# A change to a kernel

A Trainium2 kernel in raw Bass. Each change is traced through the code before it is run; then its result is given, and at the end why.

## The inputs

From the reference program:

~~~python
kernel_name = 'mk_decoder_postln_d2_seqx_r4_166b43'
~~~

The reference program's inputs, by name, type and shape:

~~~text
x: float32 [4, 512, 256]
ctx_768: float32 [4, 1024, 192]
L0_attn_w_attn: float32 [768, 256]
L0_attn_b_attn: float32 [768]
L0_attn_w_proj: float32 [256, 256]
L0_attn_b_proj: float32 [256]
L0_xattn_Wq: float32 [256, 256]
L0_xattn_bq: float32 [256]
L0_xattn_Wk: float32 [256, 192]
L0_xattn_bk: float32 [256]
L0_xattn_Wv: float32 [256, 192]
L0_xattn_bv: float32 [256]
L0_xattn_Wo: float32 [256, 256]
L0_xattn_bo: float32 [256]
L0_ffn_norm_gamma: float32 [256]
L0_ffn_slot_norm_gamma: float32 [256]
L0_ffn_slot_embeds: float32 [8, 128, 256]
L0_ffn_w1: float32 [8, 256, 1024]
L0_ffn_b1: float32 [8, 1024]
L0_ffn_w2: float32 [8, 1024, 256]
L0_ffn_b2: float32 [8, 256]
L1_attn_w_qkv: float32 [256, 768]
L1_attn_w_o: float32 [256, 256]
L1_xattn_wq: float32 [256, 256]
L1_xattn_bq: float32 [256]
L1_xattn_wk: float32 [192, 256]
L1_xattn_bk: float32 [256]
L1_xattn_wv: float32 [192, 256]
L1_xattn_bv: float32 [256]
L1_xattn_wo: float32 [256, 256]
L1_xattn_bo: float32 [256]
L1_ffn_ln1_g: float32 [256]
L1_ffn_ln1_b: float32 [256]
L1_ffn_ln2_g: float32 [256]
L1_ffn_ln2_b: float32 [256]
L1_ffn_Wq: float32 [256, 256]
L1_ffn_bq: float32 [256]
L1_ffn_Wk: float32 [256, 256]
L1_ffn_bk: float32 [256]
L1_ffn_Wv: float32 [256, 256]
L1_ffn_bv: float32 [256]
L1_ffn_Wp: float32 [256, 256]
L1_ffn_bp: float32 [256]
L1_ffn_gate_W: float32 [256, 8]
L1_ffn_gate_b: float32 [8]
L1_ffn_exp_W1: float32 [8, 256, 1024]
L1_ffn_exp_b1: float32 [8, 1024]
L1_ffn_exp_W2: float32 [8, 1024, 256]
L1_ffn_exp_b2: float32 [8, 256]
~~~

## The kernel

This version passes the check below. Parts that the changes do not touch are left out, as marked.

~~~python
from contextlib import ExitStack, contextmanager
import concourse.bass as bass
from concourse import mybir
import numpy as np
F32 = mybir.dt.float32
F32R = mybir.dt.float32r
BF16 = mybir.dt.bfloat16
U32 = mybir.dt.uint32
ALU = mybir.AluOpType
ACT = mybir.ActivationFunctionType
AX_X = mybir.AxisListType.X
P = 128
BATCH, SEQ, D = 4, 512, 256
T = BATCH * SEQ
NT = T // P
QT = SEQ // P
# ... lines 17 to 22 stand in the diff
GROUPS = HEADS // GH
GD = GH * HD
NG = BATCH * GROUPS
EXPERTS, SLOTS, HID = 8, 128, 1024
HM = HID // P
TILES = 2 * T // P + EXPERTS - 1
BANK = 512
NEG_BIG = -1.0e30
LN_EPS = 1e-5
SHIFT_ROW = 96
SHIFT_END = SHIFT_ROW + 3
STACK = P
def wait_for(eng, sem, count):
    if isinstance(count, int) and count <= 0:
        return
    eng.wait_ge(sem, count)
class Core:
    def __init__(self, nc, ctx, args, out):
        self.nc, self.ctx, self.args, self.out = nc, ctx, args, out
        self.slot_stored = [ctx.enter_context(nc.semaphore(f"slot_stored{i}")) for i in range(8)]
        self.slot_count = [0] * 8
        self.psum = ctx.enter_context(nc.psum_tensor("psum", [P, 8, BANK], F32))
    def sem(self, name):
        sem = self.stage_ctx.enter_context(self.nc.semaphore(name))
        self.stage_sems.append(sem)
        return sem
    @contextmanager
    def stage(self):
        self.stage_sems = []
        with ExitStack() as self.stage_ctx:
            yield
            with self.nc.Block() as block:
                @block.gpsimd
                def _(pool):
                    for sem in self.stage_sems:
                        pool.sem_clear(sem)
    def keep(self, name, shape, dt=F32):
        return self.ctx.enter_context(self.nc.sbuf_tensor(name, shape, dt))
    def dram(self, name, shape, dt=F32):
        return self.nc.dram_tensor(name, shape, dt, kind="Internal").ap()
def staged(build_stage):
    def run(c, *args, **named):
        with c.stage():
            build_stage(c, *args, **named)
    return run
@staged
def stage_load(c):
    nc = c.nc
    c.x_tok = c.keep("x_tok", [P, NT, D])
    c.xT = c.keep("xT", [P, DK, T])
    c.rows = c.keep("rows", [P, NT, D])
    c.wo, c.bo = c.keep("wo", [P, DK, D]), c.keep("bo", [P, D])
    c.ident = c.keep("ident", [P, P])
    c.ident_bf = c.keep("ident_bf", [P, P], BF16)
    c.mask_qk = c.keep("mask_qk", [P, P], BF16)
    c.mask_kq = c.keep("mask_kq", [P, P], BF16)
    c.eps = c.keep("eps", [P, 1])
    c.early_shift = [c.keep(f"early_shift{i}", [P, GH * QT, 3], BF16) for i in range(EARLY)]
    loaded, filled, made = c.sem("x_loaded"), c.sem("const_filled"), c.sem("const_made")
    with nc.Block() as block:
        @block.sync
        def _(sp):
            sp.dma_start(c.x_tok[:, :, :], c.args["x"].rearrange("b (q p) d -> p (b q) d", p=P)).then_inc(loaded, 16)
            sp.wait_ge(loaded, 16)
        @block.gpsimd
        def _(pool):
            for t in (c.ident, c.ident_bf, c.mask_qk, c.mask_kq):
                pool.memset(t[:, :], 0.0).then_inc(filled, 1)
            pool.memset(c.eps[:, :], LN_EPS).then_inc(made, 1)
            pool.wait_ge(filled, 4)
            for t in (c.ident, c.ident_bf):
                pool.affine_select(out=t[:, :], in_=t[:, :], compare_op=ALU.not_equal, fill=1.0, base=0,
                                   pattern=[[-1, P]], channel_multiplier=1).then_inc(made, 1)
            pool.affine_select(out=c.mask_qk[:, :], in_=c.mask_qk[:, :], compare_op=ALU.is_ge, fill=NEG_BIG,
                               base=0, pattern=[[-1, P]], channel_multiplier=1).then_inc(made, 1)
            pool.affine_select(out=c.mask_kq[:, :], in_=c.mask_kq[:, :], compare_op=ALU.is_ge, fill=NEG_BIG,
                               base=0, pattern=[[1, P]], channel_multiplier=-1).then_inc(made, 1)
            pool.wait_ge(made, 5)
@staged
def stage_fetch(c, name, pairs):
# ... lines 103 to 110 left out
def stage_norm(c, name, src, tiles, layernorm=False, affine=None, rms=None, keep_tok=None, dstT=None, out=None):
    nc = c.nc
    with ExitStack() as ctx:
        def sb(n, shape, dt=F32):
            return ctx.enter_context(nc.sbuf_tensor(f"{name}_{n}", shape, dt))
# ... lines 116 to 130 left out
        with nc.Block() as block:
# ... lines 132 to 189 left out
            if dstT is not None:
                @block.tensor
                def _(pe):
# ... lines 193 to 196 left out
                    for t in range(0, tiles, QT):
                        for k in range(DK):
                            u = t // QT * DK + k
# ... lines 200 to 205 left out
            def _(act):
                squared = 0
                n = 0
                for _ in range(passes):
                    act.wait_ge(dve, 2 * tiles + n * (3 * tiles + 1))
                    act.activation(root[:, n, :], mean_var[:, n, :, 1], ACT.Sqrt, bias=c.eps[:, :]).then_inc(rooted, 1)
                    n += 1
                if rms:
                    if layernorm:
                        act.wait_ge(dve, 3 * tiles + 1)
                    for t in range(tiles):
                        if t >= 2:
                            act.wait_ge(evacuated, t - 1)
                        act.activation(squares[:, t % 2, :], src[:, t, :], ACT.Square,
                                       accum_out=root[:, n, t:t + 1]).then_inc(evacuated, 1)
                    act.wait_ge(evacuated, tiles)
                    act.activation(rstd[:, n, :], root[:, n, :], ACT.Sqrt).then_inc(evacuated, 1)
                    act.wait_ge(evacuated, tiles + 1)
                    act.activation(root[:, n, :], rstd[:, n, :], ACT.Copy).then_inc(rooted, 1)
                    squared = tiles + 1
                if dstT is not None:
                    for u in range(tiles // QT * DK):
                        act.wait_ge(turned, u + 1)
                        act.activation(dstT[:, u % DK, u // DK * SEQ:u // DK * SEQ + SEQ], c.psum[:, u % 8, :],
                                       ACT.Copy).then_inc(evacuated, 1)
                    act.wait_ge(evacuated, squared + tiles // QT * DK)
EARLY = 2
SHIFT_STEPS = 6
def max_units(keys, causal):
    return [(j, qt, k0, (qt + 1) * P if causal else BANK)
            for j in range(GH) for qt in range(QT) for k0 in range(0, keys, BANK)]
def load_stacks(sp, q, k, n, q_dram, k_dram, loaded):
    for blk, (qp, kp) in enumerate(((0, 0), (0, 1), (1, 0), (1, 1))):
        at = slice(HD * blk, HD * (blk + 1))
        sp.dma_start(q[at, :, :].bitcast(F32),
                     q_dram[qp, bass.ds(n * GD, GD), :].rearrange("(j d) t -> d j t", d=HD)).then_inc(loaded, 16)
        sp.dma_start(k[at, :, :].bitcast(F32),
                     k_dram[kp, bass.ds(n * GD, GD), :].rearrange("(j d) t -> d j t", d=HD)).then_inc(loaded, 16)
def shift_step(v, s_shift, at, k, max_parts, row_max, rest, shift):
    if k:
        v.wait_ge(s_shift, at + k)
    if k == 0:
        ins = v.tensor_reduce(row_max[:, :], max_parts[:, :].rearrange("p (u k) -> p u k", u=GH * QT),
                              axis=AX_X, op=ALU.max)
    elif k == 1:
        ins = v.tensor_scalar(shift[:, :, 0], row_max[:, :], -1.0, None, ALU.mult)
    elif k == 2:
        ins = v.scalar_tensor_tensor(rest[:, 0, :], row_max[:, :], -1.0, shift[:, :, 0], ALU.mult, ALU.subtract)
    elif k == 3:
        ins = v.tensor_copy(shift[:, :, 1], rest[:, 0, :])
    elif k == 4:
        ins = v.tensor_tensor(rest[:, 1, :], rest[:, 0, :], shift[:, :, 1], ALU.subtract)
    else:
        ins = v.tensor_copy(shift[:, :, 2], rest[:, 1, :])
    ins.then_inc(s_shift, 1)
@staged
def stage_between(c, name, front=None, layernorm=False, affine=None, rms=None, copy_to=None, rows_to=None,
                  project=None, context=None, early=None, out=None, prefetch=()):
    nc, a = c.nc, c.args
    with ExitStack() as ctx:
        def sb(n, shape, dt=F32):
            return ctx.enter_context(nc.sbuf_tensor(f"{name}_{n}", shape, dt))
        def sem(n):
            return c.sem(f"{name}_{n}")
        CHUNKS = NT // QT
        rows = rows_to if (affine or rms) else c.x_tok
        passes = (["plain"] if layernorm else []) + (["affine"] if affine else [])
        normed = bool(passes or rms)
        TURN_BANK, FRONT_BANK, JOB_BANK = 0, 2, 4
        HELD = 4 if front and front[0] == "combine" else 8
        if front and front[0] == "output":
            _, o_tok, biased_output = front
            oT = sb("oT", [P, 2, DK, P])
        if front and front[0] == "gather":
            _, share, place, results_dram = front
            gathered = sb("gathered", [P, NT, 2, D])
            got = [sem(f"got{t}") for t in range(NT)]
        if normed:
            stats, mean_var = sb("stats", [P, NT, 6]), sb("mean_var", [P, 2, NT, 2])
            root, rstd = sb("root", [P, 2, NT]), sb("rstd", [P, 2, NT])
# ... lines 286 to 292 stand in the diff
            for i, (w, b, dst) in enumerate(split):
                for m in range(DK):
                    jobs.append(("split", src, rows_of, tiles[i][0], tiles[i][1], dst, m, chunk * BANK, per))
            if values:
                for h in range(2):
                    jobs.append(("value", src, rows_of, tiles[-1][0], None, values[1], h, chunk * BANK, per))
# ... lines 299 to 329 stand in the diff
        JOB_BANKS = 3 if early else 4
        UNIT_BANKS = (2, 3, 7)
        unit_after = []
        if early:
            q_dram, k_dram, keys, causal = early
            units = max_units(keys, causal)
            U = len(units)
            first_job = jobs_before[CHUNKS - 2]
            unit_after = [first_job + w * (len(jobs) - first_job) // (EARLY * U) for w in range(EARLY * U)]
            qs = [sb(f"early_q{i}", [4 * HD, GH, SEQ], F32R) for i in range(EARLY)]
            ks = [sb(f"early_k{i}", [4 * HD, GH, keys], F32R) for i in range(EARLY)]
            max_parts = [sb(f"early_max{i}", [P, U]) for i in range(EARLY)]
            row_max, rest = sb("early_row_max", [P, GH * QT]), sb("early_rest", [P, 2, GH * QT])
# ... lines 343 to 349 stand in the diff
        turned, xT_ready = sem("turned"), sem("xT_ready")
        bank_full, head_done, bank_read = sem("bank_full"), sem("head_done"), sem("bank_read")
        stored, base = c.slot_stored, list(c.slot_count)
        halves, out_stored = sem("halves"), sem("out_stored")
        with nc.Block() as block:
            @block.sync
            def _(sp):
                for tile, ap in zip(coef, coefs):
                    sp.dma_start(tile[:, :], ap.partition_broadcast(P)).then_inc(coef_in, 16)
                for i, (dst, src, columns) in enumerate(w_loads):
                    sp.dma_start(dst, src, allow_slow_non_contiguous=columns).then_inc(w_in if i < w_own else ctx_in, 16)
                for dst, src, sem_of in prefetch:
                    sp.dma_start(dst, src).then_inc(sem_of, 16)
                for u, (kind, _, _, _, _, dst, part, first, per) in enumerate(jobs):
                    if early and u == jobs_before[1] + 4:
                        for x in range(jobs_before[1]):
                            sp.wait_ge(stored[x % HELD], base[x % HELD] + 16 * (x // HELD + 1))
                        for i in range(EARLY):
                            load_stacks(sp, qs[i], ks[i], i, q_dram, k_dram, s_qk[i])
                    sp.wait_ge(bank_read, u + 1)
                    b, at = first // per, first % per
                    if kind == "split":
                        row = b * D + part * P
                        sp.dma_start(dst[:, row:row + P, at:at + BANK].rearrange("a p t -> p a t"),
                                     held[:, u % HELD, :, :]).then_inc(stored[u % HELD], 16)
                    else:
                        kt = at // P + 2 * part
                        sp.dma_start(dst[b * GROUPS:(b + 1) * GROUPS, :, kt:kt + 2, :].rearrange("g p t d -> p g (t d)"),
                                     held[:, u % HELD, 0, :].rearrange("p (g m) -> p g m", g=GROUPS)
                                     ).then_inc(stored[u % HELD], 16)
                if out is not None:
                    for n in range(CHUNKS):
                        sp.wait_ge(rows_ready, QT * (n + 1))
                        sp.dma_start(out[n].rearrange("(q p) d -> p q d", p=P),
                                     rows[:, n * QT:(n + 1) * QT, :]).then_inc(out_stored, 16)
                    sp.wait_ge(out_stored, 16 * CHUNKS)
                for s in range(HELD):
                    c.slot_count[s] += 16 * len(range(s, len(jobs), HELD))
                    wait_for(sp, stored[s], c.slot_count[s])
            add_bias = bool(front and front[0] == "output" and biased_output)
            @block.gpsimd
# ... lines 391 to 396 stand in the diff
                            pool.indirect_dma_start(gathered[:, t, x, :], None, results_dram[:, :],
                                                    bass.IndirectOffsetOnAxis(ap=place[:, x, t:t + 1], axis=0)
                                                    ).then_inc(got[t], 16)
                if add_bias:
                    for t in range(NT):
                        pool.tensor_tensor(c.x_tok[:, t, :], c.x_tok[:, t, :], c.bo[:, :], ALU.add).then_inc(biased, 1)
                if copy_to is not None:
                    for t in range(NT):
                        pool.wait_ge(plain_done, t // QT * QT + QT)
                        pool.tensor_copy(copy_to[:, t, :], c.x_tok[:, t, :]).then_inc(copied, 1)
            @block.tensor
            def _(pe):
                def output_of(n):
                    def turn(t):
                        wait_for(pe, o_read, t - 1)
                        for k in range(DK):
                            ins = pe.transpose(c.psum[:, TURN_BANK + t % 2, k * P:(k + 1) * P],
                                               o_tok[:, t, k * P:(k + 1) * P], c.ident[:, :])
                        ins.then_inc(o_turned, 1)
                    wait_for(pe, xT_ready, (n - 1) * DK)
                    turn(n * QT)
                    for t in range(n * QT, n * QT + QT):
                        if t + 1 < n * QT + QT:
                            turn(t + 1)
                        pe.wait_ge(o_read, t + 1)
                        wait_for(pe, added, t - 1)
                        for k in range(DK):
                            ins = pe.matmul(c.psum[:, FRONT_BANK + t % 2, 0:D], oT[:, t % 2, k, :], c.wo[:, k, :],
                                            start=k == 0, stop=k == DK - 1)
                        ins.then_inc(projected, 1)
                def combine_of(n):
                    for t in range(n * QT, n * QT + QT):
                        wait_for(pe, added, t - 1)
                        for e in range(EXPERTS):
                            ins = pe.matmul(c.psum[:, FRONT_BANK + t % 2, 0:D], front[1][:, e, t, :],
                                            front[2][:, e, t // QT, :], start=e == 0, stop=e == EXPERTS - 1)
                        ins.then_inc(projected, 1)
                def turn_rows(n):
                    if normed:
                        pe.wait_ge(rows_ready, QT * (n + 1))
                    for k in range(DK):
                        wait_for(pe, xT_ready, (n - 1) * DK + k + 1)
                        for q in range(QT):
                            ins = pe.transpose(c.psum[:, TURN_BANK + k, q * P:(q + 1) * P],
                                               rows[:, n * QT + q, k * P:(k + 1) * P], c.ident[:, :])
                        ins.then_inc(turned, 1)
                def maximum_scores(w):
                    i, (j, qt, k0, width) = w // U, units[w % U]
                    if w % U == 0:
                        pe.wait_ge(s_qk[i], 128)
                    if w == 0 and front:
                        pe.wait_ge(added, NT)
                    wait_for(pe, unit_read, w - 2)
                    bank = UNIT_BANKS[w % 3]
                    ins = pe.matmul(c.psum[:, bank, 0:width], qs[i][:, j, qt * P:(qt + 1) * P],
                                    ks[i][:, j, k0:k0 + width], start=True, stop=not causal)
                    if causal:
                        ins = pe.matmul(c.psum[:, bank, qt * P:(qt + 1) * P], c.ident_bf[:, :],
                                        c.mask_qk[:, :], start=False, stop=True)
                    ins.then_inc(unit_full, 1)
                def products(first, end):
                    for u in range(first, end):
# ... lines 459 to 464 stand in the diff
                            for k in range(2):
                                if kind == "split":
                                    ins = pe.matmul(c.psum[:, bank, :], w[:, k, part * P:(part + 1) * P],
                                                    src[:, k, token:token + BANK], start=k == 0, stop=k == 1)
                                else:
                                    t = token + (2 * part + half) * P
                                    ins = pe.matmul(c.psum[:, bank, half * D:(half + 1) * D], src[:, k, t:t + P],
                                                    w[:, k, :], start=k == 0, stop=k == 1)
                        ins.then_inc(bank_full, 1)
                        for x in range(len(unit_after)):
                            if unit_after[x] == u:
                                maximum_scores(x)
                for n in range(CHUNKS + 1):
                    if n < CHUNKS and front and front[0] != "gather":
                        (output_of if front[0] == "output" else combine_of)(n)
                    if n and out is None:
                        turn_rows(n - 1)
                        if project:
                            if n == 1:
                                pe.wait_ge(w_in, 16 * w_own)
                            pe.wait_ge(xT_ready, DK * n)
                            products(jobs_before[n - 1], jobs_before[n])
            @block.scalar
            def _(act):
                def heads(first, end):
                    for u in range(first, end):
                        kind, _, _, _, b, _, part, _, _ = jobs[u]
                        if kind == "split":
                            act.wait_ge(bank_full, u + 1)
                            if u >= HELD:
                                act.wait_ge(stored[u % HELD], base[u % HELD] + 16 * (u // HELD))
                            act.activation(held[:, u % HELD, 0, :].bitcast(F32R), c.psum[:, JOB_BANK + u % JOB_BANKS, :],
                                           ACT.Identity, bias=b[:, part:part + 1]).then_inc(head_done, 1)
                def output_turned(tiles):
                    for t in tiles:
                        act.wait_ge(o_turned, t + 1)
                        wait_for(act, projected, t - 1)
                        act.activation(oT[:, t % 2, :, :],
                                       c.psum[:, TURN_BANK + t % 2, 0:DK * P].rearrange("p (k n) -> p k n", k=DK),
                                       ACT.Copy).then_inc(o_read, 1)
                def rows_turned(n):
                    for k in range(DK):
                        act.wait_ge(turned, DK * n + k + 1)
                        act.activation(c.xT[:, k, n * SEQ:(n + 1) * SEQ], c.psum[:, TURN_BANK + k, :],
                                       ACT.Copy).then_inc(xT_ready, 1)
                def roots(n):
                    own = slice(n * QT, n * QT + QT)
                    for i in range(len(passes)):
                        act.wait_ge(aggregated, QT * (n * len(passes) + i + 1))
                        act.activation(root[:, i, own], mean_var[:, i, own, 1], ACT.Sqrt,
                                       bias=c.eps[:, :]).then_inc(rooted, 1)
                    if rms:
                        if layernorm:
                            act.wait_ge(plain_done, QT * (n + 1))
                        for t in range(n * QT, n * QT + QT):
                            wait_for(act, squared, t - 1)
                            act.activation(squares[:, t % 2, :], c.x_tok[:, t, :], ACT.Square,
                                           accum_out=rstd[:, 1, t:t + 1]).then_inc(squared, 1)
                        act.wait_ge(squared, QT * (n + 1))
                        act.activation(root[:, 1, own], rstd[:, 1, own], ACT.Sqrt).then_inc(rooted, 1)
                AHEAD = 2
                has_output = bool(front and front[0] == "output")
                for n in range(CHUNKS + 1):
                    if has_output and n < CHUNKS:
                        output_turned(range(n * QT + (AHEAD if n == 1 else 0), (n + 1) * QT))
                    if has_output and n == 0:
                        output_turned(range(QT, QT + AHEAD))
                    if n and out is None:
                        rows_turned(n - 1)
                    if n < CHUNKS:
                        roots(n)
                    if project:
                        if n == 0:
                            act.wait_ge(w_in, 16 * w_own)
                            wait_for(act, zeroed, len(no_bias))
                        else:
                            heads(jobs_before[n - 1], jobs_before[n])
            @block.vector
            def _(v):
                inverts = 0
# ... lines 545 to 592 left out
                def maximum(w):
# ... lines 594 to 597 left out
                    if w % U == U - 1:
                        v.wait_ge(unit_read, w + 1)
                        for k in range(SHIFT_STEPS):
                            shift_step(v, s_shift, SHIFT_STEPS * i, k, max_parts[i], row_max, rest, c.early_shift[i])
                        v.wait_ge(s_shift, SHIFT_STEPS * (i + 1))
                def tails(first, end):
                    nonlocal heads
                    for u in range(first, end):
                        kind, _, _, _, b, _, part, _, _ = jobs[u]
# ... lines 607 to 621 left out
                def add_front(n):
# ... lines 623 to 634 left out
                    for t in tiles:
                        v.wait_ge(projected, t + 1)
                        if add_bias:
                            v.wait_ge(biased, t + 1)
                        v.tensor_tensor(c.x_tok[:, t, :], c.psum[:, FRONT_BANK + t % 2, 0:D], c.x_tok[:, t, :],
                                        ALU.add).then_inc(added, 1)
                for n in range(CHUNKS + 1):
# ... lines 642 to 646 left out
                    if project:
                        if n == 0:
                            v.wait_ge(w_in, 16 * w_own)
                            wait_for(v, zeroed, len(no_bias))
                        else:
                            tails(jobs_before[n - 1], jobs_before[n])
def attention_plan(KT, units, causal):
# ... lines 654 to 660 left out
    for s, (t, h) in enumerate(slots):
        while u < len(units) and sum(cost[:u]) * sum(load) <= sum(load[:s]) * sum(cost):
            plan.append(("unit", 2, u))
            if u < SHIFT_STEPS:
                plan.append(("chain", 1, u))
            u += 1
        if s in shift_slots:
            plan.append(("shift", 1, shift_slots.index(s)))
        plan.append(("scores", 0, s))
        if h == 1:
            plan += [("values", 0, t - 1)] if t else [("values", -1, KT - 1), ("drain", -1, 0)]
        if s == 4:
            plan.append(("turn", -1, 0))
    return plan + [("unit", 2, v) for v in range(u, len(units))]
@staged
def stage_attention(c, name, q_dram, k_dram, v_dram, v_bias, o_tok, keys, causal, w_out, b_out):
# ... lines 677 to 694 left out
        at = ring_uses.index(event)
# ... lines 696 to 702 left out
    with ExitStack() as ctx:
        def sb(n, shape, dt=F32):
            return ctx.enter_context(nc.sbuf_tensor(f"{name}_{n}", shape, dt))
# ... lines 706 to 713 left out
        rest = sb("rest", [P, 2, GH * QT])
# ... lines 715 to 732 left out
        with nc.Block() as block:
# ... lines 734 to 798 left out
            def _(pe):
# ... lines 800 to 852 left out
                def values(g, b, r, t, n, like, event):
# ... lines 854 to 869 left out
                run_plan(pe, {"unit": unit, "shift": shift_rows, "scores": scores, "values": values, "turn": turn})
# ... lines 871 to 894 left out
            def _(v):
# ... lines 896 to 902 left out
                def chain(g, b, r, k, n, like, event):
# ... lines 904 to 907 left out
                    shift_step(v, s_shift, SHIFT_STEPS * (g - EARLY), k, max_parts[r % 2], row_max, rest, shift)
# ... lines 909 to 922 left out
def stage_experts(c, name, w1, b1, w2, b2, tokens_of, eo):
    nc = c.nc
    with ExitStack() as ctx:
        def sb(n, shape, dt=F32):
            return ctx.enter_context(nc.sbuf_tensor(f"{name}_{n}", shape, dt))
        up = [sb(f"up{i}", [P, DK, HID]) for i in range(2)]
# ... lines 929 to 936 left out
        tiles = BANK // P
        UP_BANKS = 4
        with nc.Block() as block:
# ... lines 940 to 958 left out
            def _(pe):
                def body(e, pair, r):
                    pe.wait_ge(w_in[r], (pair + 1) * per_load)
                    for m in range(HM):
                        wait_for(pe, s_gelu, e * HM + m - UP_BANKS + 1)
                        for k in range(DK):
                            ins = pe.matmul(c.psum[:, m % UP_BANKS, :], up[r][:, k, m * P:(m + 1) * P],
                                            tokens_of(e, k), start=k == 0, stop=k == DK - 1)
# ... lines 967 to 995 left out
def soft_moe(c, name, before, after):
    nc, a = c.nc, c.args
    ES = EXPERTS * SLOTS
    with ExitStack() as ctx:
        def keep(n, shape):
            return ctx.enter_context(nc.sbuf_tensor(f"soft_{n}", shape, F32))
        slots_T = keep("slots_T", [P, EXPERTS, DK, BATCH * SLOTS])
        combine = keep("combine", [P, EXPERTS, NT, P])
        with nc.sbuf_tensor("soft_slot_T", [P, DK, ES], F32) as slot_T:
# ... lines 1005 to 1014 left out
def stage_soft_routes(c, h_tok, slot_T, slots_T, combine):
    nc = c.nc
    with ExitStack() as ctx:
        def sb(n, shape, dt=F32):
            return ctx.enter_context(nc.sbuf_tensor(f"route_{n}", shape, dt))
        def sem(n):
            return c.sem(f"route_{n}")
        jobs = []
        for b in range(BATCH):
            jobs += [("dispatch", b, e) for e in range(EXPERTS)] + [("combine", b, q) for q in range(QT)]
            jobs += [("slots", b, k) for k in range(DK)]
        soft = [i for i, job in enumerate(jobs) if job[0] != "slots"]
# ... lines 1027 to 1035 left out
        def banks(i):
            return 2 if jobs[i][0] != "dispatch" else 1
        def dispatches_to(i):
            return sum(job[0] == "dispatch" for job in jobs[:i + 1])
        def scores_of(i):
            kind, _, e = jobs[i]
            return logits[:, e:e + 1, :] if kind == "dispatch" else c.psum[:, 2 * (i % DEEP):2 * (i % DEEP) + 2, :]
        def slots_before(i):
            return sum(job[0] == "slots" for job in jobs[:i])
        with nc.Block() as block:
            @block.tensor
            def _(pe):
                def fill(i):
                    kind, b, n = jobs[i]
                    if i >= DEEP:
                        if jobs[i - DEEP][0] == "dispatch":
# ... lines 1052 to 1056 left out
                    if kind == "slots":
                        pe.wait_ge(s_out, max(place[x] for x in soft if jobs[x][:2] == ("dispatch", b)) + 1)
                    if kind == "combine" and n == 0:
                        pe.wait_ge(s_kept, (b + 1) * EXPERTS)
                    for h in range(banks(i)):
                        bank = c.psum[:, 2 * (i % DEEP) + h, :]
                        if kind == "dispatch":
                            for k in range(DK):
                                ins = pe.matmul(bank, slot_T[:, k, n * SLOTS:(n + 1) * SLOTS],
                                                c.xT[:, k, b * SEQ:(b + 1) * SEQ], start=k == 0, stop=k == DK - 1)
# ... lines 1067 to 1085 left out
                for i in range(len(jobs)):
                    while left and (left[0] <= i - 3 or jobs[i][0] == "slots" and jobs[left[0]][:2] == ("dispatch", jobs[i][1])):
# ... lines 1088 to 1092 left out
            def _(v):
                def lows(i):
                    n = place[i]
                    v.wait_ge(s_full, i + 1)
                    kind, b, e = jobs[i]
                    if kind == "dispatch":
                        if b and e == 0:
                            v.wait_ge(s_full, max(x for x in soft if jobs[x][:2] == ("combine", b - 1)) + 1)
# ... lines 1101 to 1111 left out
                for i in range(len(jobs) + 1):
                    if i < len(jobs) and i in place:
# ... lines 1114 to 1117 left out
            def _(act):
# ... lines 1119 to 1124 left out
                def evacuate(i):
                    kind, b, x = jobs[i]
# ... lines 1127 to 1135 left out
                def slots(i):
                    _, b, k = jobs[i]
# ... lines 1138 to 1142 left out
                for i in range(len(jobs) + 2):
# ... lines 1144 to 1147 left out
                    if i < len(jobs) and i not in place:
                        slots(i)
def token_moe(c, before, block_in, after, rows_dram, rows_filled):
    nc, a = c.nc, c.args
    results_dram = c.dram("expert_results", (TILES * P, D))
    with ExitStack() as ctx:
# ... lines 1154 to 1161 left out
        gate_w, gate_b, down_b = keep("gate_w", [P, DK, EXPERTS]), keep("gate_b", [P, EXPERTS]), keep("b2", [EXPERTS, D])
# ... lines 1163 to 1165 left out
        with ExitStack() as inner:
            up = inner.enter_context(nc.sbuf_tensor("routed_up", [P, EXPERTS, DK, HID], F32))
# ... lines 1168 to 1179 left out
def stage_routed_experts(c, up, up_in, down, down_in, expert_of, rows_dram, results_dram):
# ... lines 1181 to 1184 left out
    with ExitStack() as ctx:
        def sb(n, shape, dt=F32):
            return ctx.enter_context(nc.sbuf_tensor(f"routed_{n}", shape, dt))
        def sem(n):
            return c.sem(f"routed_{n}")
        bias = sb("bias", [P, EXPERTS * HM])
        rows = [sb(f"rows{i}", [P, D]) for i in range(2)]
        rows_T = [sb(f"rows_T{i}", [P, DK, P]) for i in range(2)]
# ... lines 1193 to 1216 left out
        with nc.Block() as block:
# ... lines 1218 to 1237 left out
            def _(pe):
                def body(s, pair):
                    if at := tile_at(s, pair, 0):
# ... lines 1241 to 1243 left out
                        for k in range(DK):
# ... lines 1245 to 1247 left out
                    if at := tile_at(s, pair, 1):
# ... lines 1249 to 1251 left out
                        for h in range(HALVES):
                            wait_for(pe, raw_read, (t - 1) * HALVES + h + 1)
                            for k in range(DK):
                                ins = pe.matmul(c.psum[:, UP_BANK + h, :], rows_T[r][:, k, :],
                                                up[:, bass.ds(e, 1), k, h * BANK:(h + 1) * BANK].rearrange("p o n -> p (o n)"),
                                                start=k == 0, stop=k == DK - 1)
# ... lines 1258 to 1324 left out
def stage_gate(c, gate_w, gate_b, down_b, gate_in, share, place, expert_of, block_in, h_tok, rows_dram,
# ... lines 1326 to 1328 left out
    with ExitStack() as ctx:
        def sb(n, shape, dt=F32):
            return ctx.enter_context(nc.sbuf_tensor(f"gate_{n}", shape, dt))
        def sem(n):
            return c.sem(f"gate_{n}")
        weight_T = c.xT[0:E, 0, :]
        logits, top = sb("logits", [P, NT, E]), sb("top", [P, NT, 8])
        at, at_f = sb("at", [P, NT, 8], U32), sb("at_f", [P, NT, 8])
# ... lines 1337 to 1340 left out
        both = sb("both", [P, NT, E], BF16)
        earlier = sb("earlier", [P, NT + 1, E], BF16)
# ... lines 1343 to 1354 left out
        with nc.Block() as block:
# ... lines 1356 to 1379 left out
            def _(pe):
                pe.wait_ge(gate_in, 48)
                for t in range(NT):
                    for k in range(DK):
                        ins = pe.matmul(c.psum[:, LOGIT_BANK, t * E:(t + 1) * E], c.xT[:, k, t * P:(t + 1) * P],
                                        gate_w[:, k, :], start=k == 0, stop=k == DK - 1)
# ... lines 1386 to 1471 left out
def build(nc, args, out):
    with ExitStack() as ctx:
# ... lines 1474 to 1478 left out
        k_cross = c.dram("k_parts_cross", (2, BATCH * D, CTX_SEQ))
        v_self = c.dram("v_self", (NG, P, SEQ // P, GD))
        v_cross = c.dram("v_cross", (NG, P, CTX_SEQ // P, GD))
# ... lines 1482 to 1484 left out
        def cross_products(wq, wk, wv, bq, bk):
            return dict(project=(((wq, bq, q_dram),), None), context=(((wk, bk, k_cross),), (wv, v_cross)),
                        early=(q_dram, k_cross, CTX_SEQ, False))
# ... lines 1488 to 1494 left out
        stage_attention(c, "c0", q_dram, k_cross, v_cross, bv, c.rows, CTX_SEQ, False, wo, bo)
# ... lines 1496 to 1502 left out
        stage_attention(c, "c1", q_dram, k_cross, v_cross, bv, c.rows, CTX_SEQ, False, wo, bo)
# ... lines 1504 to 1517 left out
def kernel(**inputs):
# ... lines 1519 to 1522 left out
    for name, value in inputs.items():
# ... lines 1524 to 1526 left out
        if name == "ctx_768":
            name, a = "ctxT", a.reshape(CT, CTX_D).T
# ... lines 1529 to 1537 left out
~~~

## The check

Each version is built for the chip and then run in the instruction-level simulator with its race detector on. The run must end, and the outputs must be finite and agree with the reference within bounds. A version can fail by a data race, a semaphore race, a deadlock, NaN or inf, wrong values, a read of memory that it has not written, or a refusal by the build. The simulator fills memory that was never written with NaN and refuses most reads of bytes that still belong to an earlier tile. The race detector takes semaphore waits and drains, with what follows from them, as order. Queue order serves between TensorE's matmuls and transposes, except in the row-tile case below; on another engine it does not order a compute instruction's write after an earlier compute instruction's read, whatever the distance. It also counts as data races, when nothing orders them, two engines on one PSUM bank and 32-partition quadrant, reads included; two matmuls from different row tiles of one tiling mode into one bank and quadrant; and two Pool instructions in which different Q7 cores both read or both write the same 16 partitions, the cores being counted from each operand's start partition. A wait on an engine's compute instruction covers its earlier compute instructions. Most reads of SBUF or PSUM bytes last written under another tensor's name are refused, padding included.

## Change 1, to the kernel above

~~~diff
--- before.py
+++ after.py
@@ -17,6 +17,7 @@
 DK = D // P
 CTX_SEQ, CTX_D = 1024, 192
 CP = CTX_D // 2
+CREST = CTX_D - P
 CT = BATCH * CTX_SEQ
 HEADS, HD = 16, 16
 GH = 4
@@ -286,7 +287,7 @@
         coefs = list(affine or ()) + ([rms] if rms else [])
         coef = [sb(f"coef{i}", [P, D]) for i in range(len(coefs))]
         squares = sb("squares", [P, 2, D]) if rms else None
-        jobs, w_loads, no_bias = [], [], []
+        jobs, w_loads, no_bias, short = [], [], [], []
         jobs_before = [0] * (CHUNKS + 1)
         def add_jobs(n, what, src, rows_of, tiles, chunk, per):
             split, values = what
@@ -299,31 +300,39 @@
         def weight_tiles(n, what, rows_of):
             split, values = what
             tiles = []
+            def fetch(tile, w):
+                if rows_of == P:
+                    w_loads.append((tile[:, :, :], w.rearrange("(k p) n -> p k n", p=P), False))
+                else:
+                    w_loads.append((tile[:, 0, :], w[0:P, :], False))
+                    w_loads.append((tile[0:CREST, 1, :], w[P:CTX_D, :], False))
+                    short.append(tile[CREST:P, 1, :])
             for i, (w, b, _) in enumerate(split):
-                tiles.append((sb(f"{n}_w{i}", [rows_of, 2, D]), sb(f"{n}_b{i}", [P, DK])))
-                w_loads.append((tiles[-1][0][:, :, :], w.rearrange("(k p) n -> p k n", p=rows_of), False))
+                tiles.append((sb(f"{n}_w{i}", [P, 2, D]), sb(f"{n}_b{i}", [P, DK])))
+                fetch(tiles[-1][0], w)
                 if b is not None:
                     w_loads.append((tiles[-1][1][:, :], b.rearrange("(k p) -> p k", p=P), True))
                 else:
                     no_bias.append(tiles[-1][1])
             if values:
-                tiles.append((sb(f"{n}_wv", [rows_of, 2, D]), None))
-                w_loads.append((tiles[-1][0][:, :, :], values[0].rearrange("(k p) n -> p k n", p=rows_of), False))
+                tiles.append((sb(f"{n}_wv", [P, 2, D]), None))
+                fetch(tiles[-1][0], values[0])
             return tiles
         if project:
             own_tiles = weight_tiles("own", project, P)
             w_own = len(w_loads)
             if context:
-                ctx_T = sb("ctx_T", [CP, 2, CT])
-                context_tiles = weight_tiles("context", context, CP)
-                for k in range(2):
-                    w_loads.append((ctx_T[:, k, :], a["ctxT"][k * CP:(k + 1) * CP, :], False))
+                ctx_T = sb("ctx_T", [P, 2, CT])
+                context_tiles = weight_tiles("context", context, CTX_D)
+                w_loads.append((ctx_T[:, 0, :], a["ctxT"][0:P, :], False))
+                w_loads.append((ctx_T[0:CREST, 1, :], a["ctxT"][P:CTX_D, :], False))
+                short.append(ctx_T[CREST:P, 1, :])
             for n in range(CHUNKS):
                 add_jobs(n, project, c.xT, P, own_tiles, n, SEQ)
                 if context:
                     per_batch = CTX_SEQ // BANK
                     for chunk in range(n * per_batch, (n + 1) * per_batch):
-                        add_jobs(n, context, ctx_T, CP, context_tiles, chunk, CTX_SEQ)
+                        add_jobs(n, context, ctx_T, CTX_D, context_tiles, chunk, CTX_SEQ)
                 jobs_before[n + 1] = len(jobs)
         if project:
             held = sb("held", [P, HELD, 2, BANK])
@@ -343,7 +352,7 @@
         s_qk = [sem(f"early_in{i}") for i in range(EARLY)]
         unit_full, unit_read, s_shift = sem("early_full"), sem("early_read"), sem("early_shift")
         coef_in, w_in, ctx_in = sem("coef_in"), sem("w_in"), sem("ctx_in")
-        zeroed, biased, copied = sem("zeroed"), sem("biased"), sem("copied")
+        zeroed, biased, copied, blank = sem("zeroed"), sem("biased"), sem("copied"), sem("blank")
         o_turned, o_read, projected, added = sem("o_turned"), sem("o_read"), sem("projected"), sem("added")
         measured, aggregated, rooted, inverted = sem("measured"), sem("aggregated"), sem("rooted"), sem("inverted")
         plain_done, rows_ready, squared, scaled = sem("plain_done"), sem("rows_ready"), sem("squared"), sem("scaled")
@@ -391,6 +400,10 @@
             def _(pool):
                 for tile in no_bias:
                     pool.memset(tile[:, :], 0.0).then_inc(zeroed, 1)
+                for rest in short:
+                    pool.memset(rest, 0.0).then_inc(blank, 1)
+                if short:
+                    pool.wait_ge(blank, len(short))
                 if front and front[0] == "gather":
                     for t in range(NT):
                         for x in range(2):
@@ -459,6 +472,7 @@
                         kind, src, _, w, _, _, part, token, _ = jobs[u]
                         if src is not c.xT and u == jobs_before[0] + DK:
                             pe.wait_ge(ctx_in, 16 * (len(w_loads) - w_own))
+                            pe.wait_ge(blank, len(short))
                         wait_for(pe, bank_read, u - JOB_BANKS + 1)
                         bank = JOB_BANK + u % JOB_BANKS
                         for half in range(1 if kind == "split" else 2):
~~~

### Trace

1. The hunks in order.
- Hunk 1 adds `CREST = CTX_D - P` = 192 − 128 = 64.
- Hunk 2 adds the list `short`.
- Hunk 3 adds `fetch`. Weight tiles become `[P, 2, D]`. Context weights load as 128 rows into slice 0 and 64 rows into partitions 0:64 of slice 1. `ctx_T` grows from `[96, 2, CT]` to `[128, 2, CT]` and loads the same way. Partitions 64:128 of slice 1 go into `short`. `rows_of` for context becomes 192. It touches `w_loads`, `w_in`, `ctx_in`.
- Hunk 4 adds the semaphore `blank`.
- Hunk 5 adds Pool memsets over `short`, each `then_inc(blank, 1)`, and a Pool wait on `blank`.
- Hunk 6 adds `pe.wait_ge(blank, len(short))` at the first context job.

2. Loads and counts. For `cross_products`, `project` is one split (wq, bq) with no values. With bq given, the own loads are the weight and the bias, so `w_own` = 2. With `rows_of == P`, `fetch` emits the same single rearranged DMA as before. For context, the split (wk, bk) gives two weight loads plus the bias load when bk is given, wv gives two, and `ctx_T` gives two: 7, against 5 before. The sync loop sends `w_in if i < w_own else ctx_in`, and the TensorE wait is `16 * (len(w_loads) - w_own)` = 112, the full sum of everything on `ctx_in`. No partial count is waited on, so this closes.

3. The contraction. The products read `w[:, k, ...]` and `src[:, k, ...]` over the whole partition dimension. For k = 0, partition p holds row p of both the weight and `ctxT`, rows 0 to 127. For k = 1, partitions 0 to 63 hold rows 128 to 191 of both, and partitions 64 to 127 hold zeros in both. The sum covers rows 0 to 191 once each, plus 0 × 0. Before, the split was rows 0–95 and 96–191 on both sides. The DRAM shapes agree: `w[P:CTX_D, :]` is [64, 256] into `tile[0:64, 1, :]`, and `a["ctxT"][128:192, :]` is [64, 4096] into `ctx_T[0:64, 1, :]`. Is `rows_of` = 192 used as a slice anywhere? It is stored in the job tuple, and the four printed unpackings (sync, `products`, `heads`, `tails`) drop the third field as `_`. The value serves only the test in `fetch`.

4. Who writes every byte read. `context_w0` and `context_wv`: slice 0 by DMA on all 128 partitions, slice 1 by DMA on 0:64 and by memset on 64:128. `ctx_T`: the same. `short` holds three entries, appended in the order wk tile, wv tile, `ctx_T`. All are written under the tile's own name. The DMA into partitions 0:64 and the memset into 64:128 of slice 1 touch disjoint partitions, so they need no order between them.

5. Order before the first read. `jobs_before[0]` = 0 and `DK` = 2. Chunk 0 has jobs 0 and 1 for q with `src` = `c.xT`. Job 2 is the first with `src` = `ctx_T`, and `u == jobs_before[0] + DK` = 2 holds there. TensorE waits for `ctx_in` ≥ 112 and `blank` ≥ 3, and only then issues the matmuls of job 2. Each context chunk gives 2 split and 2 value jobs, two chunks a batch, so 10 jobs a batch and 40 in all; jobs 3 to 39 follow job 2 in TensorE's queue behind those waits. No other engine reads the three tiles. `blank` is raised only by Pool, three times, and both waits name 3. In self-attention stages every job has `src is c.xT`, so the wait is never reached, and `if short` skips the Pool wait. `blank` is made by `sem`, so the stage clears it in the block that follows.

6. The Pool neighbours. The check counts as a race two Pool instructions in which different Q7 cores both write the same 16 partitions, with cores counted from each operand's start partition. The Trainium skill, page GPSIMD Engine Reference, states that consecutive Pool instructions are no barrier between the cores, so a wait is needed where the rule applies. The three new memsets start at partition 64, so core 0 writes partitions 64–79, core 1 writes 80–95, core 2 writes 96–111 and core 3 writes 112–127. Among themselves the three agree core for core, and they write different tiles.

7. What follows them on Pool. The gather DMAs, the `add_bias` `tensor_tensor` on `c.x_tok[:, t, :]` and the `copy_to` copies start at partition 0, where core 4 writes partitions 64–79. That is a different core on the same partitions as the new memsets. The line `pool.wait_ge(blank, len(short))` stands between them and closes this side.

8. What precedes them on Pool. `for tile in no_bias: pool.memset(tile[:, :], 0.0).then_inc(zeroed, 1)` writes all 128 partitions from partition 0, so core 4 writes 64–79, core 5 writes 80–95, and so on. The first `short` memset follows directly, with no `pool.wait_ge(zeroed, ...)` between. If `no_bias` is non-empty in a stage with context, core 4 of the earlier memset and core 0 of the later one both write partitions 64–79 with nothing ordering them; the rule as worded speaks of the same partitions, not the same bytes, and that is a data race on every schedule. `no_bias` is filled only where bq or bk is `None`. The calls of `cross_products` lie in lines 1488 to 1494 and 1496 to 1502, which are left out, so whether either bias is `None` cannot be read. The printed lines show only that the `None` path exists and that both cross layers pass a `bv` and `bo`. The suspicion stays open.

9. Legality and space. The Trainium skill, page SBUF — State Buffer, takes an operand's partitions from dim 0; `tile[CREST:P, 1, :]` starts at partition 64, a quadrant and core boundary, spans 64 partitions, lies in SBUF and is fp32. The matmuls now have K = 128 from partition 0, the same tile form as the q products, with unchanged PSUM banks and `start`/`stop` flags. Bytes per partition are unchanged (32 KiB for `ctx_T`, 2 KiB a weight tile), and a tile of 96 partitions already reserved them on all 128. One more semaphore is added. The `ctx_T` memset of 4096 elements a partition delays later Pool work but waits on nothing, so no cycle forms.

10. Weighing. Values, counts, first writes, space and the order to TensorE all close on printed lines. The riskiest new access is the Pool memset starting at partition 64; `pool.wait_ge(blank, len(short))` closes it against later Pool work and `pe.wait_ge(blank, len(short))` against its readers. The one open point is the `no_bias` memset before it, which would give a data race only if a cross layer has a bias of `None`, and that rests on unprinted lines. On what is printed, the forecast is a pass, with a data race as the alternative.

Verdict before the run: it passes the check (chance of passing: 62 in 100).

### Result

The version passed the check. It also gave the right result on a Trainium2 chip.

## Why change 1 passed

A near version failed with a data race:

~~~text
RaceCondition: Serialization hazard (Pool instruction with Q7 core 0 writing SBUF partitions 64-79 then Pool instruction with Q7 core 4 writing SBUF partitions 64-79): the earlier instruction is Pool instruction #40 and engine Pool is only synchronized with Pool instructions through #37 when the current instruction issues; two Q7 cores both reading, or both writing, the same 16 SBUF partitions at the same time can corrupt data and hang the Pool engine (seen on trn2 hardware). Make the Pool engine wait for the earlier instruction's completion before it issues the current one.
Earlier instruction:
[cut]
~~~

From that version to this one:

~~~diff
--- before.py
+++ after.py
@@ -403,4 +403,6 @@
                 for rest in short:
                     pool.memset(rest, 0.0).then_inc(blank, 1)
+                if short:
+                    pool.wait_ge(blank, len(short))
                 if front and front[0] == "gather":
                     for t in range(NT):
~~~

The three `short` memsets start at partition `CREST` = 64, while the other printed Pool memsets, adds and copies of the stage start at partition 0. The deciding rule comes from the check and the message: cores are counted from the operand's start partition, and two different Q7 cores must not write the same 16 partitions unordered, even in different tiles.

In the near version, #40 (core 0 on partitions 64-79) is likely the last `short` memset, that of `ctx_T`: 40 − 37 = 3 = `len(short)`. The later instruction (core 4) is likely the `tensor_tensor` on `c.x_tok[:, t, :]` or the `copy_to` copy. `pool.wait_ge(blank, len(short))` orders all three memsets before that work. In the original kernel these instructions needed no wait under this rule, because equal start partitions give equal cores.

On trn2 this has been seen to corrupt data and hang the engine, as the message says; the near version was not run on a chip.

Values hold because weights and `ctx_T` split 128 + 64 alike, both tails are zero, and `pe.wait_ge(blank, len(short))` precedes job 2.

The trace in hindsight. Step 7 decided it, naming `pool.wait_ge(blank, len(short))`. One clause there is false: "The gather DMAs ... where core 4 writes partitions 64–79". For a Pool DMA a pair of Q7 cores generates descriptors, and the DMA engines write the data.

The counts hold: 7 loads, 112, 40 jobs, 32 KiB. Steps 2, 5 and 8 rested on left-out calls. Step 8's doubt is settled for the check: the `no_bias` memset stands without a wait in the passing version and was not flagged, so `no_bias` is likely empty where `short` is filled.

To carry over. When a change adds a Pool instruction whose operand starts at a partition other than 0, compare it with the Pool instructions before and after it by partition range, not by tile. Look for a Pool wait that covers the earlier one, or a drain, on each side.
